# A change to a kernel

A Trainium2 kernel in Tile for eight cores. Each change is traced through the code before it is run; then its result is given, and at the end why.

## The inputs

From the reference program:

~~~python
kernel_name = 'mk_seq_preln_d1_jaxref_r4_7fe4c6'
~~~

The reference program's inputs, by name, type and shape, before any split over the cores:

~~~text
L0_attn_x: bfloat16 [2, 4096, 256]
L0_attn_ln1_g: bfloat16 [256]
L0_attn_ln1_b: bfloat16 [256]
L0_attn_wq: bfloat16 [256, 256]
L0_attn_wk: bfloat16 [256, 256]
L0_attn_wv: bfloat16 [256, 256]
L0_attn_wo: bfloat16 [256, 256]
L0_attn_ln2_g: bfloat16 [256]
L0_attn_ln2_b: bfloat16 [256]
L0_attn_w1: bfloat16 [256, 1024]
L0_attn_w2: bfloat16 [1024, 256]
L0_ffn_CB: bfloat16 [256, 256]
L0_ffn_SCB: bfloat16 [256]
L0_ffn_bias: bfloat16 [256]
~~~

## The kernel

This version passes the check below. Parts that the changes do not touch are left out, as marked.

~~~python
import ml_dtypes
import numpy as np
from concourse import bass, mybir
from concourse.libnrt import ArmIdentity
from concourse.replica_groups import get_dma_mask_from_physical
BF = mybir.dt.bfloat16
F32 = mybir.dt.float32
I8 = mybir.dt.int8
AF = mybir.ActivationFunctionType
OP = mybir.AluOpType
ET = mybir.EngineType
EPS = 1e-5
def input_shard_spec():
    return {"L0_attn_x": ("core_a", ("core_b", "hbm"), None)}
def _target(arm, rank):
    base = arm.logical - arm.logical % 8
    for k in range(128):
        a = ArmIdentity(k, n=128)
        if a.logical == base + rank:
            return a.pa
    raise AssertionError
def _consts():
    ident = np.eye(128, dtype=np.float32)
    p = np.arange(128)
    blk = (p[:, None] // 16 == p[None, :] // 16).astype(np.float32)
    hm = np.zeros((128, 2, 16), np.float32)
    for c in range(2):
        hm[p, c, c * 8 + p // 16] = 1.0
    cen = np.concatenate([ident - 1.0 / 256.0, np.full((128, 128), -1.0 / 256.0, np.float32)], axis=1)
    row = (p[:, None] == 0) * np.ones((1, 128), np.float32)
    return np.concatenate([ident, blk, hm.reshape(128, -1), row, cen], axis=1).astype(ml_dtypes.bfloat16)
def _sel():
    sel = np.zeros((64, 4, 2, 128), np.float32)
    for t in range(4):
        for c in range(2):
            for d in range(128):
                sel[t * 16 + c * 8 + d // 16, t, c, d] = 1.0
    return sel.reshape(64, -1).astype(ml_dtypes.bfloat16)
def kernel(tc, ins, outs):
    nc = tc.nc
    x = ins["L0_attn_x"]
    out = outs[0]
    NT = 8
    CHUNKS = [(0, 1), (1, 1), (2, 2), (4, 2), (6, 1), (7, 1)]
    NCH = len(CHUNKS)
    table = nc.inline_tensor(_consts())
    seltab = nc.inline_tensor(_sel())
    with (
        tc.sbuf_pool(name="const", bufs=1) as cp,
        tc.sbuf_pool(name="act", bufs=1) as ap,
        tc.sbuf_pool(name="work", bufs=4) as wp,
        tc.psum_pool(name="ps", bufs=2) as pp,
        tc.manual_schedule(),
    ):
        def mm_tile(shape, name, dt=F32):
            return pp.tile(shape, dt, name=name, tag="mm", bufs=3)
        def tp_tile(name):
            return pp.tile([128, 1024], BF, name=name, tag="tp", bufs=2)
        def ff_tile(shape, name):
            return pp.tile(shape, F32, name=name, tag="ff", bufs=3)
        kvmine = cp.tile([128, 132], F32, name="kvmine")
        kvall = cp.tile([128, 3, 132], F32, name="kvall")
        kvx = [kvmine[:, 0:128].bitcast(BF)] + [kvall[:, i, 0:128].bitcast(BF) for i in range(3)]
        recv = [cp.tile([128, 7, n, 256], BF, name=f"recv{i}") for i, (t0, n) in enumerate(CHUNKS)]
        xt = ap.tile([128, NT, 256], BF, name="xt")
        xv = x[0].rearrange("(p t) d -> p t d", p=128)
        cb = cp.tile([128, 672], BF, name="cbf")
        row1 = cb[:, 288:416]
        cen = cb[:, 416:672]
        sel = cp.tile([64, 1024], BF, name="sel")
        zsel = ap.tile([128, 2, 16], BF, name="zsel")
        hm = cb[:, 256:288].rearrange("p (c h) -> p c h", c=2)
        ident = cb[:, 0:128]
        blkm = cb[:, 128:256]
        vec = cp.tile([4, 128], BF, name="vec")
        vec2 = cp.tile([6, 128], BF, name="vec2")
        brow = cp.tile([128, 256], BF, name="brow")
        ones = cp.tile([128, 512], BF, name="ones")
        mhalf = cp.tile([128, 16], F32, name="mhalf")
        cst = cp.tile([128, 4], F32, name="cst")
        cols = cp.tile([128, 4], F32, name="cols")
        g2b = cp.tile([128, 4], F32, name="g2b")
        scbs = cp.tile([128, 2], F32, name="scbs")
        mv = ap.tile([128, NT, 2], F32, name="mv1")
        lg = ap.tile([128, NT], F32, name="lg")
        r01 = ap.tile([128, NT], F32, name="r01")
        tw = ap.tile([128, NT], F32, name="tw")
        nmr = ap.tile([128, NT], F32, name="nmr")
        rr = ap.tile([128, NT], F32, name="rr")
        shift = ap.tile([128, NT], F32, name="shift")
        n1 = ap.tile([128, NT, 256], BF, name="n1")
        uT = [ap.tile([128, 1024], BF, name=f"uT{h}") for h in range(2)]
        phk = ap.tile([128, NT, 256], BF, name="phk")
        phq = ap.tile([128, 2, 1024], BF, name="phq")
        phn = ap.tile([128, 2, 1024], BF, name="phn")
        vs = ap.tile([128, NT, 256], BF, name="vs")
        cws = cp.tile([128, 2, 256], BF, name="cws")
        cm_ = cp.tile([128, 2], F32, name="cm_")
        cT = cp.tile([128, 2, 256], BF, name="cT")
        zall = ap.tile([128, 2], F32, name="zall")
        z2 = ap.tile([128, 2], F32, name="z2")
        zblk = ap.tile([128, 2, 128], BF, name="zblk")
        zmb = ap.tile([128, 2, 128], BF, name="zmb")
        Ps = ap.tile([128, 2, 256], BF, name="Ps")
        def loadw(name, kc, n, eng):
            t = cp.tile([128, kc, n], BF, name="w_" + name)
            eng.dma_start(out=t[:], in_=ins[name][:].rearrange("(c p) n -> p c n", p=128))
            return t
        def loadv(v, i, name):
            nc.gpsimd.dma_start(out=v[2 * i:2 * i + 2, :], in_=ins[name][:].rearrange("(c d) -> c d", c=2))
        def stats1(c):
            stats(xt[:, 2 * c:2 * c + 2, :], mv[:, 2 * c:2 * c + 2, :], 2)
        def lnexp(c):
            s = slice(2 * c, 2 * c + 2)
            nc.scalar.activation(lg[:, s], mv[:, s, 1], AF.Ln, bias=cst[:, 0:1], scale=1.0 + EPS)
            nc.scalar.activation(r01[:, s], lg[:, s], AF.Exp, scale=-0.5)
        def norm1(c):
            for t in (2 * c, 2 * c + 1):
                nc.vector.tensor_scalar(n1[:, t, :], xt[:, t, :], mv[:, t, 0:1], r01[:, t:t + 1], op0=OP.subtract, op1=OP.mult)
        tps = {}
        kps = {}
        eks = {}
        def trans1(c):
            tps[c] = [tp_tile("tp"), ff_tile([128, 512], "tq").bitcast(BF)]
            for h in range(2):
                for i in range(2):
                    nc.tensor.transpose(tps[c][h][:, 128 * i:128 * i + 128], n1[:, 2 * c + i, 128 * h:128 * h + 128], ident)
        def evac1(c):
            for h in range(2):
                if h == 1:
                    nc.vector.tensor_scalar(uT[h][:, 256 * c:256 * c + 256], tps[c][h][:, 0:256], cols[:, h:h + 1], cols[:, 2 + h:3 + h], op0=OP.mult, op1=OP.add)
                else:
                    nc.scalar.activation(uT[h][:, 256 * c:256 * c + 256], tps[c][h][:, 0:256], AF.Identity, bias=cols[:, 2 + h:3 + h], scale=cols[:, h:h + 1])
        def kmm1(c, w):
            kps[c] = mm_tile([128, 2, 256], "kp")
            warm(kps[c][:, 0, :], w)
            nc.tensor.matmul(kps[c][:].rearrange("p a b -> p (a b)"), row1, ones[:], start=True, stop=False)
        def kmm(c):
            kp = kps[c]
            for i in range(2):
                for h in range(2):
                    nc.tensor.matmul(kp[:, i, :], uT[h][:, 256 * c + 128 * i:256 * c + 128 * i + 128], wk[:, h, :], start=False, stop=(i == 1 and h == 1))
        def kexp(c):
            eks[c] = wp.tile([128, 2, 256], BF, name="ek")
            nc.scalar.activation(eks[c][:], kps[c][:], AF.Exp, bias=cst[:, 2:3])
        def kphi(c):
            nc.vector.scalar_tensor_tensor(phk[:, 2 * c:2 * c + 2, :], kps[c][:], 1.0, eks[c][:], op0=OP.max, op1=OP.min)
        def gmmt(t):
            for h in range(2):
                nc.tensor.matmul(G[h][:], n1[:, t, 128 * h:128 * h + 128], phk[:, t, :], start=(t == 0), stop=(t == NT - 1))
        qps, eqs = {}, {}
        def qrow(c):
            if c not in qps:
                qps[c] = mm_tile([128, 2, 256], "qp")
            nc.tensor.matmul(qps[c][:].rearrange("p a b -> p (a b)"), row1, ones[:], start=True, stop=False)
        def qmm(c):
            for m in range(2):
                for h in range(2):
                    nc.tensor.matmul(qps[c][:, m, :], wq[:, h, 128 * m:128 * m + 128], uT[h][:, 256 * c:256 * c + 256], start=False, stop=(m == 1 and h == 1))
        def qexp(c):
            eqs[c] = wp.tile([128, 2, 256], BF, name="eq")
            nc.scalar.activation(eqs[c][:], qps[c][:], AF.Exp, bias=cst[:, 2:3])
        def qphi(c):
            nc.vector.scalar_tensor_tensor(phq[:, :, 256 * c:256 * c + 256], qps[c][:], 1.0, eqs[c][:], op0=OP.max, op1=OP.min)
        dps, rds = {}, {}
        def warm(dst, k):
            for _ in range(k):
                nc.tensor.matmul(dst, ones[:, 0:128], ones[:, 0:dst.shape[1]], start=True, stop=True)
        def den0(k):
            t0, n = CHUNKS[k]
            if k not in dps:
                dps[k] = ff_tile([128, 2, 128 * n], "dp")
            for c in range(2):
                nc.tensor.matmul(dps[k][:, c, :], zblk[:, c, :], phq[:, c, 128 * t0:128 * (t0 + n)], start=True, stop=True)
        def den0act(k):
            n = CHUNKS[k][1]
            ld = wp.tile([128, 2, 128 * n], F32, name=f"ld{n}")
            nc.scalar.activation(ld[:], dps[k][:], AF.Ln, bias=cst[:, 1:2])
            rds[k] = ap.tile([128, 2, 128 * n], BF, name=f"rd{k}")
            nc.scalar.activation(rds[k][:], ld[:], AF.Exp, scale=-1.0)
        dht, rTs = {}, {}
        def denh(j):
            dht[j] = ff_tile([128, 4, 16], "dh")
            for i in range(4):
                t = 4 * j + i
                for c in range(2):
                    nc.tensor.matmul(dht[j][:, i, :], phq[:, c, 128 * t:128 * t + 128], zsel[:, c, :], start=(c == 0), stop=(c == 1))
        def denhact(j):
            ld = wp.tile([128, 64], F32, name="ldh")
            nc.scalar.activation(ld[:], dht[j][:].rearrange("p a b -> p (a b)"), AF.Ln, bias=cst[:, 1:2])
            dht[j] = wp.tile([128, 64], BF, name="rdh")
            nc.scalar.activation(dht[j][:], ld[:], AF.Exp, scale=-1.0)
        def denht(j):
            tp = tp_tile("tph")
            nc.tensor.transpose(tp[0:64, 0:128], dht[j][:], ident)
            rTs[j] = ap.tile([64, 128], BF, name=f"rT{j}")
            nc.vector.tensor_copy(rTs[j][:], tp[0:64, 0:128])
        def denb(k):
            t0, n = CHUNKS[k]
            rds[k] = ff_tile([128, 2, 128 * n], "db")
            for c in range(2):
                for i in range(n):
                    j, u = divmod(t0 + i, 4)
                    nc.tensor.matmul(rds[k][:, c, 128 * i:128 * i + 128], sel[:, 256 * u + 128 * c:256 * u + 128 * c + 128], rTs[j][:], start=True, stop=True)
        def denmul(k, pool=False):
            t0, n = CHUNKS[k]
            ts = slice(128 * t0, 128 * (t0 + n))
            (nc.gpsimd if pool else nc.vector).tensor_tensor(phn[:, :, ts], phq[:, :, ts], rds[k][:], op=OP.mult)
        S = [dict() for _ in range(NCH)]
        def stats_a(src, n):
            st = [wp.tile([128, 6], F32, name=f"st{i}") for i in range(n)]
            for i in range(n):
                nc.vector.bn_stats(st[i][:], src[:, i, :])
            return st
        def stats_b(st, dst, n):
            for i in range(n):
                nc.vector.bn_aggr(dst[:, i, :], st[i][:])
        def stats(src, dst, n):
            st = [wp.tile([128, 6], F32, name=f"st{i}") for i in range(n)]
            for i in range(n):
                nc.vector.bn_stats(st[i][:], src[:, i, :])
            for i in range(n):
                nc.vector.bn_aggr(dst[:, i, :], st[i][:])
        def rstd(mv_t, n):
            e = wp.tile([128, n], F32, name=f"e{n}")
            r = wp.tile([128, n], F32, name=f"r{n}")
            nc.gpsimd.tensor_scalar(e[:], mv_t[:, :, 1], EPS, None, op0=OP.add)
            nc.gpsimd.tensor_tensor(r[:], e[:], mhalf[:, 0:n], op=OP.pow)
            return r
        def yalloc(c):
            S[c]["yp"] = mm_tile([128, CHUNKS[c][1], 256], "yp")
        def ymm(c):
            t0, n = CHUNKS[c]
            if "yp" not in S[c]:
                yalloc(c)
            yp = S[c]["yp"]
            for i in range(n):
                t = t0 + i
                for h in range(2):
                    nc.tensor.matmul(yp[:, i, :], phn[:, h, 128 * t:128 * t + 128], Ps[:, h, :], start=(h == 0), stop=(h == 1))
        def x2i(c, i):
            t0, n = CHUNKS[c]
            if "x2" not in S[c]:
                S[c]["x2"] = wp.tile([128, n, 256], BF, name=f"x2_{n}")
                S[c]["m2"] = wp.tile([128, n, 2], F32, name=f"m2_{n}")
            t = t0 + i
            nc.vector.scalar_tensor_tensor(S[c]["x2"][:, i, :], xt[:, t, :], rr[:, t:t + 1], S[c]["yp"][:, i, :], op0=OP.mult, op1=OP.add)
        def x2(c):
            t0, n = CHUNKS[c]
            for i in range(n):
                x2i(c, i)
            stats(S[c]["x2"], S[c]["m2"], n)
        def rstd_act(c):
            n = CHUNKS[c][1]
            e = wp.tile([128, n], F32, name=f"e{n}")
            S[c]["r2"] = r = wp.tile([128, n], F32, name=f"r{n}")
            nc.scalar.activation(e[:], S[c]["m2"][:, :, 1], AF.Ln, bias=cst[:, 3:4])
            nc.scalar.activation(r[:], e[:], AF.Exp, scale=-0.5)
        def rstd2(c):
            S[c]["r2"] = rstd(S[c]["m2"], CHUNKS[c][1])
        def sxadd(c):
            t0, n = CHUNKS[c]
            S[c]["sx"] = sx = wp.tile([128, n, 256], BF, name=f"sx_{n}")
            nc.gpsimd.tensor_tensor(sx[:], S[c]["x2"][:], xt[:, t0:t0 + n, :], op=OP.add)
        def pool2(c):
            if "r2" not in S[c]:
                rstd2(c)
            sxadd(c)
        def norm2(c, pool=False):
            t0, n = CHUNKS[c]
            S[c]["n2"] = n2 = wp.tile([128, n, 256], BF, name=f"n2_{n}")
            for i in range(n):
                (nc.gpsimd if pool else nc.vector).tensor_scalar(n2[:, i, :], S[c]["x2"][:, i, :], S[c]["m2"][:, i, 0:1], S[c]["r2"][:, i:i + 1], op0=OP.subtract, op1=OP.mult)
        def transn(c, key):
            t0, n = CHUNKS[c]
            tp = tp_tile("tpn")
            v = tp[:, 0:256 * n].rearrange("p (h n) -> p h n", h=2)
            S[c]["tp" + key] = v
            for i in range(n):
                for h in range(2):
                    nc.tensor.transpose(v[:, h, 128 * i:128 * i + 128], S[c][key][:, i, 128 * h:128 * h + 128], ident)
        def evach(c, eng="DVE"):
            t0, n = CHUNKS[c]
            S[c]["hT"] = hT = wp.tile([128, 2, 128 * n], BF, name=f"hT_{n}")
            for h in range(2):
                if eng == "DVE":
                    nc.vector.tensor_scalar(hT[:, h, :], S[c]["tpn2"][:, h, :], g2b[:, h:h + 1], g2b[:, 2 + h:3 + h], op0=OP.mult, op1=OP.add)
                else:
                    nc.scalar.activation(hT[:, h, :], S[c]["tpn2"][:, h, :], AF.Identity, bias=g2b[:, 2 + h:3 + h], scale=g2b[:, h:h + 1])
        def groups(c):
            return 2 * CHUNKS[c][1]
        def ff1(c, g):
            t0, n = CHUNKS[c]
            per = 4 // n
            hT = S[c]["hT"]
            if ("fp", g) not in S[c]:
                S[c]["fp", g] = ff_tile([128, per, 128 * n], "fp")
            fp = S[c]["fp", g]
            for j in range(per):
                f = g * per + j
                for h in range(2):
                    nc.tensor.matmul(fp[:, j, :], w1[:, h, 128 * f:128 * f + 128], hT[:, h, :], start=(h == 0), stop=(h == 1))
        def quant(c, g, eng="DVE"):
            t0, n = CHUNKS[c]
            per = 4 // n
            if ("qi", g // 2) not in S[c]:
                S[c]["qi", g // 2] = wp.tile([128, 2 * per, 128 * n], I8, name=f"qi_{n}")
            u = g % 2
            dst = S[c]["qi", g // 2][:, u * per:u * per + per, :]
            if eng == "DVE":
                nc.vector.tensor_scalar(dst, S[c]["fp", g][:], 127.0, -128.0, op0=OP.min, op1=OP.max)
            else:
                nc.scalar.activation(dst, S[c]["fp", g][:], AF.Identity)
        def gelu(c, g2):
            t0, n = CHUNKS[c]
            per = 4 // n
            S[c]["ge", g2] = wp.tile([128, 2 * per, 128 * n], BF, name=f"ge_{n}", bufs=3)
            nc.scalar.activation(S[c]["ge", g2][:], S[c]["qi", g2][:], AF.Gelu_apprx_tanh, scale=0.1)
        def ff2(c, part):
            t0, n = CHUNKS[c]
            if part == 0:
                if "x4p" not in S[c]:
                    S[c]["x4p"] = mm_tile([128, n, 256], "x4p")
                nc.tensor.matmul(S[c]["x4p"][:].rearrange("p a b -> p (a b)"), ident, S[c]["sx"][:].rearrange("p a b -> p (a b)"), start=True, stop=False)
            for f in range(4 * part, 4 * part + 4):
                ge = S[c]["ge", part if n == 2 else 0]
                for i in range(n):
                    nc.tensor.matmul(S[c]["x4p"][:, i, :], ge[:, f % ge.shape[1], 128 * i:128 * i + 128], w2[:, f, :], start=False, stop=(f == 7 and i == n - 1))
        def evac4(c, eng="ACT"):
            t0, n = CHUNKS[c]
            S[c]["x4"] = wp.tile([128, n, 256], BF, name=f"x4_{n}")
            for i in range(n):
                col = shift[:, t0 + i:t0 + i + 1]
                if eng == "ACT":
                    nc.scalar.activation(S[c]["x4"][:, i, :], S[c]["x4p"][:, i, :], AF.Identity, bias=col)
                else:
                    nc.vector.tensor_scalar(S[c]["x4"][:, i, :], S[c]["x4p"][:, i, :], col, None, op0=OP.add)
        def stats4(c):
            t0, n = CHUNKS[c]
            S[c]["m3"] = m3 = wp.tile([128, n, 2], F32, name=f"m3_{n}")
            stats(S[c]["x4"], m3, n)
        def rstd3(c):
            S[c]["r3"] = rstd(S[c]["m3"], CHUNKS[c][1])
        def x4bias(c):
            n = CHUNKS[c][1]
            S[c]["x4b"] = wp.tile([128, n, 256], F32, name=f"x4b_{n}", bufs=3)
            nc.gpsimd.tensor_tensor(S[c]["x4b"][:], S[c]["x4"][:], brow[:].unsqueeze(1).to_broadcast([128, n, 256]), op=OP.add)
        def cpy(eng, dst, src):
            if eng == "ACT":
                nc.scalar.copy(dst, src)
            else:
                nc.vector.tensor_copy(dst, src)
        def evaca(c, eng="ACT"):
            t0, n = CHUNKS[c]
            S[c]["aT"] = aT = wp.tile([128, 2, 128 * n], BF, name=f"aT_{n}")
            cpy(eng, aT[:], S[c]["tpx4"])
        def cbmm(c):
            t0, n = CHUNKS[c]
            if "op" not in S[c]:
                S[c]["op"] = mm_tile([128, n, 256], "op_")
            op_ = S[c]["op"]
            for i in range(n):
                for h in range(2):
                    nc.tensor.matmul(op_[:, i, :], S[c]["aT"][:, h, 128 * i:128 * i + 128], cT[:, h, :], start=(h == 0), stop=(h == 1))
        def evaco(c, i):
            t0, n = CHUNKS[c]
            if "ot" not in S[c]:
                S[c]["ot"] = wp.tile([128, n, 256], BF, name=f"ot_{n}")
            nc.vector.scalar_tensor_tensor(S[c]["ot"][:, i, :], S[c]["op"][:, i, :], S[c]["r3"][:, i:i + 1], S[c]["x4b"][:, i, :], op0=OP.mult, op1=OP.add)
        ov = out[:].rearrange("b s d -> (b s) d").rearrange("(r p t) d -> p r t d", r=8, p=128)
        def send(cc, c):
            t0, n = CHUNKS[c]
            ts = slice(t0, t0 + n)
            ot = S[c]["ot"]
            for arm in tc.SwitchCoreId([ET.Pool, ET.SP], n=128):
                rank = arm.logical % 8
                if rank == 0:
                    cc.wait_inc(cc.sems[1 + c], 3 * 16 + 4 * 8, acquire=[recv[c][:]])
                    nc.sync.dma_start(out=ov[:, 1:8, ts, :], in_=recv[c][:])
                else:
                    pa = _target(arm, 0)
                    mask = get_dma_mask_from_physical(arm.pa.phys, pa.phys)
                    own_sem = {NCH - 2: cc.sems[1 + NCH], NCH - 1: cc.sems[2 + NCH]}.get(c)
                    cc.remote_dma(recv[c][:, rank - 1, :, :], ot[:], remote_sem=cc.sems[1 + c], pid=pa.pnc, routing_id=pa.rid,
                                  dma_engine_mask=mask, local_sem=own_sem)
                    if c == NCH - 1:
                        for k in (NCH - 2, NCH - 1):
                            cc.wait_inc(cc.sems[3 + k], bin(mask).count("1"), acquire_for_writing=[S[k]["ot"][:]], block_collective=True)
        with tc.manual_schedule():
            for i in range(2):
                nc.sync.dma_start(out=xt[:, 2 * i:2 * i + 2, :], in_=xv[:, 2 * i:2 * i + 2, :])
            for i, n in enumerate(("L0_attn_ln1_g", "L0_attn_ln1_b")):
                nc.scalar.dma_start(out=vec[2 * i:2 * i + 2, :], in_=ins[n][:].rearrange("(c d) -> c d", c=2))
            nc.scalar.preload_act_table_set("natural_log_exp_and_others")
            nc.sync.dma_start(out=cb[:], in_=table[:])
            wk = loadw("L0_attn_wk", 2, 256, nc.gpsimd)
# ... lines 397 to 413 left out
            for _ in range(8):
                nc.tensor.matmul(wps[:], ones[:, 0:128], ones[:], start=True, stop=True)
            nc.vector.memset(cst[:, 3:4], EPS)
            A = {}
            sts = {}
            def bn1(t):
                sts[t] = ap.tile([128, 6], F32, name=f"bs{t}")
                nc.vector.bn_stats(sts[t][:], xt[:, t, :])
            def aggr1(c):
                for t in (2 * c, 2 * c + 1):
                    nc.vector.bn_aggr(mv[:, t, :], sts[t][:])
            def ln1(c):
                q = slice(2 * c, 2 * c + 2)
                nc.scalar.activation(lg[:, q], mv[:, q, 1], AF.Ln, bias=cst[:, 0:1], scale=1.0 + EPS)
            def ex1(c):
                q = slice(2 * c, 2 * c + 2)
                nc.scalar.activation(r01[:, q], lg[:, q], AF.Exp, scale=-0.5)
            def nmr1(t):
                nc.gpsimd.tensor_scalar(nmr[:, t:t + 1], mv[:, t, 0:1], r01[:, t:t + 1], -1.0, op0=OP.mult, op1=OP.mult)
            def nrm1(t, eng):
                if eng != "ACT":
                    (nc.gpsimd if eng == "POOL" else nc.vector).tensor_scalar(n1[:, t, :], xt[:, t, :], mv[:, t, 0:1], r01[:, t:t + 1], op0=OP.subtract, op1=OP.mult)
                else:
                    nc.scalar.activation(n1[:, t, :], xt[:, t, :], AF.Identity, bias=nmr[:, t:t + 1], scale=r01[:, t:t + 1])
            def vecT():
                A["vps"] = ff_tile([128, 512], "vps").bitcast(BF)
                nc.tensor.transpose(A["vps"][:, 0:4], vec[:], ident[0:4, 0:4])
            def trn(c, h):
                A["tp", c, h] = tp_tile("tp") if h == 0 else ff_tile([128, 512], "tq").bitcast(BF)
                for i in range(2):
                    nc.tensor.transpose(A["tp", c, h][:, 128 * i:128 * i + 128], n1[:, 2 * c + i, 128 * h:128 * h + 128], ident)
            def evc(c, h, eng):
                dst, src = uT[h][:, 256 * c:256 * c + 256], A["tp", c, h][:, 0:256]
                if eng == "DVE":
                    nc.vector.tensor_scalar(dst, src, cols[:, h:h + 1], cols[:, 2 + h:3 + h], op0=OP.mult, op1=OP.add)
                else:
                    nc.scalar.activation(dst, src, AF.Identity, bias=cols[:, 2 + h:3 + h], scale=cols[:, h:h + 1])
            def kalloc(c):
                kps[c] = mm_tile([128, 2, 256], "kp")
            def krow(c):
                if c not in kps:
                    kalloc(c)
                nc.tensor.matmul(kps[c][:].rearrange("p a b -> p (a b)"), row1, ones[:], start=True, stop=False)
            def qalloc(c):
                qps[c] = mm_tile([128, 2, 256], "qp")
            gn = [0, 0, 0]
            def valloc(c):
                A["vp", c] = ff_tile([128, 2, 256], "vp")
            def vmm(c):
                if ("vp", c) not in A:
                    valloc(c)
                for i in range(2):
                    for h in range(2):
                        nc.tensor.matmul(A["vp", c][:, i, :], uT[h][:, 256 * c + 128 * i:256 * c + 128 * i + 128], wv[:, h, :], start=(h == 0), stop=(h == 1))
            def kvalloc():
                A["kvp"] = ff_tile([128, 2, 128], "kvp")
            def kvm(t):
                for c in range(2):
                    nc.tensor.matmul(A["kvp"][:, c, :], vs[:, t, 128 * c:128 * c + 128], phk[:, t, 128 * c:128 * c + 128], start=(gn[0] == 0), stop=(gn[0] == 2 * NT - 1))
                    gn[0] += 1
            def zalloc():
                A["zp"] = tp_tile("zp").bitcast(F32)
            def zmm(t):
                for h in range(2):
                    nc.tensor.matmul(A["zp"][:, h:h + 1], phk[:, t, 128 * h:128 * h + 128], ones[:, 0:1], start=(gn[2] == 0), stop=(gn[2] == 2 * NT - 1))
                    gn[2] += 1
            def cpy(eng, dst, src):
                if eng == "ACT":
                    nc.scalar.copy(dst, src)
                else:
                    nc.vector.tensor_copy(dst, src)
            def kvmask():
                nc.vector.tensor_tensor(kvx[0].rearrange("p (c n) -> p c n", c=2), A["kvp"][:], blkm.unsqueeze(1).to_broadcast([128, 2, 128]), op=OP.mult)
            def vec2T():
                A["vps2"] = tp_tile("vps2")
                nc.tensor.transpose(A["vps2"][:, 128:134], vec2[:], ident[0:6, 0:6])
            Pp = [None, None]
            def pmm(c, r0, r1):
                if r0 == 0:
                    Pp[c] = ff_tile([128, 256], f"Pp{c}")
                for r in range(r0, r1):
                    nc.tensor.matmul(Pp[c][:], kvx[r][:, 128 * c:128 * c + 128], wo[:, c, :], start=(r == 0), stop=(r == 3))
# ... lines 496 to 558 left out
            kmm(2)
            nc.vector.scalar_tensor_tensor(shift[:], mv[:, :, 0], -1.0, rr[:], op0=OP.mult, op1=OP.mult)
            evc(3, 0, "DVE")
            cpy("ACT", vs[:, 2 * 1:2 * 1 + 2, :], A["vp", 1][:])
            zalloc()
            zmm(0)
# ... lines 565 to 574 left out
            vmm(2)
            cpy("ACT", vs[:, 2 * 3:2 * 3 + 2, :], A["vp", 3][:])
            kphi(3)
            zmm(5)
            zmm(4)
            kvm(3)
            cpy("ACT", vs[:, 2 * 2:2 * 2 + 2, :], A["vp", 2][:])
            kvm(1)
            kvm(2)
# ... lines 584 to 586 left out
            kvm(7)
            nc.vector.tensor_copy(kvmine[:, 128:130], A["zp"][:, 0:2])
            kvm(5)
            kvm(4)
# ... lines 591 to 598 left out
        with cm as cc:
            for arm in tc.SwitchCoreId([ET.Pool], n=128):
                rank = arm.logical % 8
                dsts = []
                for d in (1, 2, 3):
                    pa = _target(arm, rank ^ d)
                    dsts.append(bass.Dst(kvall[:, d - 1, 0:130], rid=pa.rid, pnc=pa.pnc, write_sem=cc.sems[0].sem))
                cc.remote_dma_fused([bass.RemoteDMATransfer(dma_engine_mask=0xFFFF, srcs=[kvmine[:, 0:130]], dsts=dsts)])
            cc.wait_inc(cc.sems[0], 48, acquire=[kvall[:]])
            with tc.manual_schedule():
                def psum_(c, eng="DVE"):
                    cpy(eng, Ps[:, c, :], Pp[c][:])
                pass
            cTr = cp.tile([128, 2, 256], BF, name="cTr")
            X = {}
            def cps_mm():
                X["cps"] = tp_tile("cps")[:, 0:512].rearrange("p (h n) -> p h n", h=2)
                for h in range(2):
                    for k in range(2):
                        nc.tensor.transpose(X["cps"][:, h, 128 * k:128 * k + 128], cws[:, k, 128 * h:128 * h + 128], ident)
            def cen_alloc():
                X["cTp"] = mm_tile([128, 2, 256], "cTp")
            def cen_mm():
                if "cTp" not in X:
                    cen_alloc()
                for h in range(2):
                    nc.tensor.matmul(X["cTp"][:, h, :], cen[:, 0:128], cTr[:, h, :], start=True, stop=False)
                    nc.tensor.matmul(X["cTp"][:, h, :], cen[:, 128:256], cTr[:, 1 - h, :], start=False, stop=True)
            def own(d):
                t0, n = CHUNKS[d]
                nc.sync.dma_start(out=ov[:, 0, t0:t0 + n, :], in_=S[d]["ot"][:])
            def den_alloc(k):
                dps[k] = ff_tile([128, 2, 128 * CHUNKS[k][1]], "dp")
            def fp_alloc(c, g):
                n = CHUNKS[c][1]
                S[c]["fp", g] = ff_tile([128, 4 // n, 128 * n], "fp")
            def x4_alloc(c):
                S[c]["x4p"] = mm_tile([128, CHUNKS[c][1], 256], "x4p")
            def op_alloc(c):
                S[c]["op"] = mm_tile([128, CHUNKS[c][1], 256], "op_")
            lds = {}
            def denln(k):
                n = CHUNKS[k][1]
                lds[k] = wp.tile([128, 2, 128 * n], F32, name=f"ld{n}", bufs=3)
                nc.scalar.activation(lds[k][:], dps[k][:], AF.Ln, bias=cst[:, 1:2])
            def denexp(k):
                n = CHUNKS[k][1]
                rds[k] = ap.tile([128, 2, 128 * n], BF, name=f"rd{k}")
                nc.scalar.activation(rds[k][:], lds[k][:], AF.Exp, scale=-1.0)
            def r3ln(c):
                n = CHUNKS[c][1]
                lds["q", c] = wp.tile([128, n], F32, name=f"e{n}")
                nc.scalar.activation(lds["q", c][:], S[c]["m3"][:, :, 1], AF.Ln, bias=cst[:, 3:4])
            def r3exp(c):
                n = CHUNKS[c][1]
                S[c]["r3"] = wp.tile([128, n], F32, name=f"r{n}")
                nc.scalar.activation(S[c]["r3"][:], lds["q", c][:], AF.Exp, scale=-0.5)
            def r2ln(c):
                n = CHUNKS[c][1]
                lds["r", c] = wp.tile([128, n], F32, name=f"e{n}")
                nc.scalar.activation(lds["r", c][:], S[c]["m2"][:, :, 1], AF.Ln, bias=cst[:, 3:4])
            def r2exp(c):
                n = CHUNKS[c][1]
                S[c]["r2"] = wp.tile([128, n], F32, name=f"r{n}")
                nc.scalar.activation(S[c]["r2"][:], lds["r", c][:], AF.Exp, scale=-0.5)
            qrow(1)
            nc.gpsimd.tensor_scalar(cws[:, 1, :], cw[:, 1, :], scbs[:, 1:1 + 1], None, op0=OP.mult)
            qexp(0)
            qmm(1)
            pmm(0, 0, 1)
            qrow(2)
            qphi(0)
            nc.gpsimd.tensor_scalar(cws[:, 0, :], cw[:, 0, :], scbs[:, 0:0 + 1], None, op0=OP.mult)
            qexp(1)
            qmm(2)
            qphi(1)
            qrow(3)
            qmm(3)
            qexp(2)
            nc.vector.tensor_reduce(z2[:], kvall[:, :, 128:130].rearrange("p r c -> p c r"), op=OP.add, axis=mybir.AxisListType.X)
            pmm(0, 1, 4)
            pmm(1, 0, 1)
            nc.vector.tensor_tensor(zall[:], kvmine[:, 128:130], z2[:], op=OP.add)
            qexp(3)
            nc.vector.tensor_scalar(zblk[:, 0, :], blkm, zall[:, 0:0 + 1], None, op0=OP.mult)
            cps_mm()
            qphi(2)
            nc.vector.tensor_scalar(zblk[:, 1, :], blkm, zall[:, 1:1 + 1], None, op0=OP.mult)
            den0(1)
            psum_(0, "ACT")
            pmm(1, 1, 4)
            cpy("DVE", cTr[:], X["cps"])
            denln(1)
            den0(0)
            psum_(1, "ACT")
            qphi(3)
            denexp(1)
            cen_alloc()
            warm(X["cTp"][:, 0, :], 2)
            cen_mm()
            denln(0)
            denmul(1, True)
            den0(2)
            denexp(0)
            cpy("DVE", cT[:], X["cTp"][:])
            den0(5)
            den0(4)
            denln(2)
            ymm(1)
            denmul(0, True)
            x2i(1, 0)
            denln(4)
            yalloc(0)
            warm(S[0]["yp"][:, 0, :], 2)
            den0(3)
            denexp(2)
            stats(S[1]["x2"], S[1]["m2"], CHUNKS[1][1])
            ymm(0)
            sxadd(1)
            denexp(4)
            x2i(0, 0)
            rstd2(1)
            denln(5)
            denmul(2, False)
            denln(3)
            stats(S[0]["x2"], S[0]["m2"], CHUNKS[0][1])
            yalloc(2)
            warm(S[2]["yp"][:, 0, :], 7)
            ymm(2)
            denmul(4, True)
            denexp(5)
            norm2(1, False)
            r2ln(0)
            denmul(5, True)
            x2i(2, 0)
            denexp(3)
            transn(1, "n2")
            ymm(4)
            x2i(2, 1)
            r2exp(0)
            sxadd(0)
            evach(1, "ACT")
            ymm(5)
            norm2(0, False)
            stats(S[2]["x2"], S[2]["m2"], CHUNKS[2][1])
            denmul(3, True)
            transn(0, "n2")
            nc.scalar.preload_act_table_set("gelu_apprx_tanh_and_others")
            ff1(1, 0)
            evach(0, "DVE")
            ff1(1, 1)
            rstd2(2)
            quant(1, 0, "DVE")
            ymm(3)
            quant(1, 1, "ACT")
            x2i(4, 0)
            ff1(0, 1)
            sxadd(2)
            gelu(1, 0)
            norm2(2, False)
            ff1(0, 0)
            x2i(3, 0)
            transn(2, "n2")
            x2i(3, 1)
            quant(0, 1, "ACT")
            sxadd(4)
            ff2(1, 0)
            evach(2, "DVE")
            quant(0, 0, "ACT")
            sxadd(3)
            ff2(1, 1)
            stats(S[4]["x2"], S[4]["m2"], CHUNKS[4][1])
            gelu(0, 0)
            ff1(2, 3)
            stats(S[3]["x2"], S[3]["m2"], CHUNKS[3][1])
            rstd2(4)
            ff1(2, 1)
            evac4(1, "ACT")
            ff1(2, 0)
            quant(2, 3, "ACT")
            x2i(5, 0)
            rstd2(3)
            norm2(4, False)
            quant(2, 1, "ACT")
            transn(1, "x4")
            ff2(0, 0)
            stats(S[5]["x2"], S[5]["m2"], CHUNKS[5][1])
            quant(2, 0, "ACT")
            x4bias(1)
            norm2(3, False)
            ff2(0, 1)
            evaca(1, "ACT")
            rstd2(5)
            stats4(1)
            gelu(2, 0)
            ff1(2, 2)
            evac4(0, "DVE")
            cbmm(1)
            rstd3(1)
            transn(3, "n2")
            norm2(5, False)
            quant(2, 2, "ACT")
            transn(0, "x4")
            stats4(0)
            ff2(2, 0)
            evach(3, "ACT")
            x4bias(0)
            evaca(0, "DVE")
            evaco(1, 0)
            own(1)
            rstd3(0)
            gelu(2, 1)
            ff1(3, 0)
            sxadd(5)
            ff1(3, 1)
            quant(3, 0, "ACT")
            ff2(2, 1)
            quant(3, 1, "DVE")
            gelu(3, 0)
            ff1(3, 3)
            evac4(2, "DVE")
            ff1(3, 2)
            quant(3, 3, "ACT")
            stats4(2)
            cbmm(0)
            x4bias(2)
            transn(2, "x4")
            quant(3, 2, "ACT")
            transn(4, "n2")
            ff2(3, 0)
            evaca(2, "ACT")
            evaco(0, 0)
            own(0)
            rstd3(2)
            gelu(3, 1)
            evach(4, "DVE")
            cbmm(2)
            send(cc, 0)
            ff2(3, 1)
            send(cc, 1)
            evaco(2, 1)
            evaco(2, 0)
            own(2)
            transn(5, "n2")
            send(cc, 2)
            ff1(4, 1)
            evac4(3, "ACT")
            evach(5, "DVE")
            ff1(4, 0)
            quant(4, 1, "ACT")
            x4bias(3)
            stats4(3)
            transn(3, "x4")
            quant(4, 0, "ACT")
            ff1(5, 0)
            evaca(3, "ACT")
            ff1(5, 1)
            rstd3(3)
            quant(5, 0, "DVE")
            gelu(4, 0)
            cbmm(3)
            evaco(3, 0)
            quant(5, 1, "ACT")
            ff2(4, 0)
            evaco(3, 1)
            own(3)
            gelu(5, 0)
            ff2(4, 1)
            send(cc, 3)
            evac4(4, "ACT")
            ff2(5, 0)
            nc.scalar.preload_act_table_set("natural_log_exp_and_others")
            x4bias(4)
            stats4(4)
            transn(4, "x4")
            ff2(5, 1)
            rstd3(4)
            evaca(4, "DVE")
            cbmm(4)
            evac4(5, "DVE")
            evaco(4, 0)
            own(4)
            x4bias(5)
            transn(5, "x4")
            stats4(5)
            evaca(5, "ACT")
            send(cc, 4)
            cbmm(5)
            r3ln(5)
            r3exp(5)
            evaco(5, 0)
            own(5)
            send(cc, 5)
~~~

## The check

Each version is built for the chip and then run in the instruction-level simulator with its race detector on. The run must end, and the outputs must be finite and agree with the reference within bounds. A version can fail by a data race, a semaphore race, a deadlock, NaN or inf, wrong values, a read of memory that it has not written, or a refusal by the build. The simulator fills memory that was never written with NaN and refuses most reads of bytes that still belong to an earlier tile. Tile gives a tile its slot at its first write; tiles of one tag take their slots in the order in which the code first writes them, while other ready work may be reordered; a deadlock over slots is found when the kernel is built.

## Change 1, to the kernel above

~~~diff
--- before.py
+++ after.py
@@ -41,7 +41,7 @@
     x = ins["L0_attn_x"]
     out = outs[0]
     NT = 8
-    CHUNKS = [(0, 1), (1, 1), (2, 2), (4, 2), (6, 1), (7, 1)]
+    CHUNKS = [(0, 1), (1, 1), (2, 1), (3, 1), (4, 1), (5, 1), (6, 1), (7, 1)]
     NCH = len(CHUNKS)
     table = nc.inline_tensor(_consts())
     seltab = nc.inline_tensor(_sel())
@@ -365,7 +365,7 @@
         def evaco(c, i):
             t0, n = CHUNKS[c]
             if "ot" not in S[c]:
-                S[c]["ot"] = wp.tile([128, n, 256], BF, name=f"ot_{n}")
+                S[c]["ot"] = wp.tile([128, n, 256], BF, name=f"ot_{n}", bufs=8 if n == 1 else 4)
             nc.vector.scalar_tensor_tensor(S[c]["ot"][:, i, :], S[c]["op"][:, i, :], S[c]["r3"][:, i:i + 1], S[c]["x4b"][:, i, :], op0=OP.mult, op1=OP.add)
         ov = out[:].rearrange("b s d -> (b s) d").rearrange("(r p t) d -> p r t d", r=8, p=128)
         def send(cc, c):
@@ -676,216 +676,263 @@
             qmm(3)
             qexp(2)
             nc.vector.tensor_reduce(z2[:], kvall[:, :, 128:130].rearrange("p r c -> p c r"), op=OP.add, axis=mybir.AxisListType.X)
+            nc.vector.tensor_tensor(zall[:], kvmine[:, 128:130], z2[:], op=OP.add)
             pmm(0, 1, 4)
+            nc.vector.tensor_scalar(zblk[:, 0, :], blkm, zall[:, 0:0 + 1], None, op0=OP.mult)
             pmm(1, 0, 1)
-            nc.vector.tensor_tensor(zall[:], kvmine[:, 128:130], z2[:], op=OP.add)
+            nc.vector.tensor_scalar(zblk[:, 1, :], blkm, zall[:, 1:1 + 1], None, op0=OP.mult)
             qexp(3)
-            nc.vector.tensor_scalar(zblk[:, 0, :], blkm, zall[:, 0:0 + 1], None, op0=OP.mult)
             cps_mm()
             qphi(2)
-            nc.vector.tensor_scalar(zblk[:, 1, :], blkm, zall[:, 1:1 + 1], None, op0=OP.mult)
             den0(1)
             psum_(0, "ACT")
             pmm(1, 1, 4)
             cpy("DVE", cTr[:], X["cps"])
             denln(1)
-            den0(0)
+            den0(2)
             psum_(1, "ACT")
             qphi(3)
             denexp(1)
             cen_alloc()
             warm(X["cTp"][:, 0, :], 2)
             cen_mm()
+            denln(2)
+            denmul(1, False)
+            den0(0)
+            den0(6)
+            denexp(2)
+            cpy("DVE", cT[:], X["cTp"][:])
+            ymm(1)
             denln(0)
-            denmul(1, True)
-            den0(2)
+            den0(5)
+            denmul(2, True)
+            x2i(1, 0)
+            denln(6)
+            yalloc(2)
+            warm(S[2]["yp"][:, 0, :], 2)
+            den0(4)
             denexp(0)
-            cpy("DVE", cT[:], X["cTp"][:])
-            den0(5)
-            den0(4)
-            denln(2)
-            ymm(1)
-            denmul(0, True)
-            x2i(1, 0)
+            stats(S[1]["x2"], S[1]["m2"], CHUNKS[1][1])
+            sxadd(1)
+            ymm(2)
             denln(4)
+            den0(3)
+            denmul(0, False)
+            denexp(6)
+            rstd2(1)
+            x2i(2, 0)
             yalloc(0)
             warm(S[0]["yp"][:, 0, :], 2)
-            den0(3)
-            denexp(2)
-            stats(S[1]["x2"], S[1]["m2"], CHUNKS[1][1])
             ymm(0)
-            sxadd(1)
+            denln(3)
+            stats(S[2]["x2"], S[2]["m2"], CHUNKS[2][1])
             denexp(4)
+            sxadd(2)
+            denln(5)
+            norm2(1, False)
+            denexp(3)
             x2i(0, 0)
-            rstd2(1)
-            denln(5)
-            denmul(2, False)
-            denln(3)
+            rstd2(2)
+            yalloc(4)
+            warm(S[4]["yp"][:, 0, :], 6)
+            transn(1, "n2")
+            denexp(5)
+            den0(7)
+            denmul(4, False)
+            evach(1, "ACT")
+            denmul(3, False)
+            warm(S[4]["yp"][:, 0, :], 1)
+            ymm(4)
             stats(S[0]["x2"], S[0]["m2"], CHUNKS[0][1])
-            yalloc(2)
-            warm(S[2]["yp"][:, 0, :], 7)
-            ymm(2)
-            denmul(4, True)
-            denexp(5)
-            norm2(1, False)
+            denmul(6, True)
+            ymm(3)
+            denln(7)
+            norm2(2, False)
+            ff1(1, 0)
+            sxadd(0)
+            x2i(4, 0)
             r2ln(0)
+            denexp(7)
+            transn(2, "n2")
+            x2i(3, 0)
+            ymm(6)
+            r2exp(0)
             denmul(5, True)
-            x2i(2, 0)
-            denexp(3)
-            transn(1, "n2")
-            ymm(4)
-            x2i(2, 1)
-            r2exp(0)
-            sxadd(0)
-            evach(1, "ACT")
+            quant(1, 0, "ACT")
+            ff1(1, 1)
+            norm2(0, False)
+            stats(S[3]["x2"], S[3]["m2"], CHUNKS[3][1])
+            evach(2, "ACT")
+            denmul(7, True)
+            transn(0, "n2")
             ymm(5)
-            norm2(0, False)
-            stats(S[2]["x2"], S[2]["m2"], CHUNKS[2][1])
-            denmul(3, True)
-            transn(0, "n2")
+            quant(1, 1, "DVE")
+            rstd2(3)
             nc.scalar.preload_act_table_set("gelu_apprx_tanh_and_others")
-            ff1(1, 0)
+            ymm(7)
             evach(0, "DVE")
-            ff1(1, 1)
-            rstd2(2)
-            quant(1, 0, "DVE")
-            ymm(3)
-            quant(1, 1, "ACT")
-            x2i(4, 0)
+            ff1(2, 1)
+            sxadd(3)
+            norm2(3, False)
+            ff1(2, 0)
+            quant(2, 1, "DVE")
+            sxadd(4)
+            gelu(1, 0)
             ff1(0, 1)
-            sxadd(2)
-            gelu(1, 0)
-            norm2(2, False)
+            x2i(6, 0)
+            transn(3, "n2")
             ff1(0, 0)
-            x2i(3, 0)
-            transn(2, "n2")
-            x2i(3, 1)
-            quant(0, 1, "ACT")
-            sxadd(4)
+            stats(S[4]["x2"], S[4]["m2"], CHUNKS[4][1])
+            sxadd(6)
+            quant(2, 0, "ACT")
             ff2(1, 0)
-            evach(2, "DVE")
+            stats(S[6]["x2"], S[6]["m2"], CHUNKS[6][1])
+            evach(3, "ACT")
+            rstd2(4)
+            quant(0, 1, "DVE")
+            ff2(1, 1)
+            gelu(2, 0)
+            rstd2(6)
+            norm2(4, False)
+            ff1(3, 0)
+            evac4(1, "DVE")
+            ff1(3, 1)
+            x2i(5, 0)
             quant(0, 0, "ACT")
-            sxadd(3)
-            ff2(1, 1)
-            stats(S[4]["x2"], S[4]["m2"], CHUNKS[4][1])
+            x4bias(1)
+            stats4(1)
+            transn(4, "n2")
+            quant(3, 0, "ACT")
+            transn(1, "x4")
+            ff2(2, 0)
+            sxadd(5)
+            evaca(1, "DVE")
             gelu(0, 0)
-            ff1(2, 3)
-            stats(S[3]["x2"], S[3]["m2"], CHUNKS[3][1])
-            rstd2(4)
-            ff1(2, 1)
-            evac4(1, "ACT")
-            ff1(2, 0)
-            quant(2, 3, "ACT")
-            x2i(5, 0)
-            rstd2(3)
-            norm2(4, False)
-            quant(2, 1, "ACT")
-            transn(1, "x4")
+            x2i(7, 0)
+            ff2(2, 1)
+            rstd3(1)
+            stats(S[5]["x2"], S[5]["m2"], CHUNKS[5][1])
+            cbmm(1)
+            quant(3, 1, "ACT")
             ff2(0, 0)
-            stats(S[5]["x2"], S[5]["m2"], CHUNKS[5][1])
-            quant(2, 0, "ACT")
-            x4bias(1)
-            norm2(3, False)
-            ff2(0, 1)
-            evaca(1, "ACT")
-            rstd2(5)
-            stats4(1)
-            gelu(2, 0)
-            ff1(2, 2)
-            evac4(0, "DVE")
-            cbmm(1)
-            rstd3(1)
-            transn(3, "n2")
-            norm2(5, False)
-            quant(2, 2, "ACT")
-            transn(0, "x4")
-            stats4(0)
-            ff2(2, 0)
-            evach(3, "ACT")
-            x4bias(0)
-            evaca(0, "DVE")
+            sxadd(7)
+            stats(S[7]["x2"], S[7]["m2"], CHUNKS[7][1])
+            evach(4, "ACT")
             evaco(1, 0)
             own(1)
-            rstd3(0)
-            gelu(2, 1)
-            ff1(3, 0)
-            sxadd(5)
-            ff1(3, 1)
-            quant(3, 0, "ACT")
-            ff2(2, 1)
-            quant(3, 1, "DVE")
+            rstd2(5)
+            ff2(0, 1)
             gelu(3, 0)
-            ff1(3, 3)
             evac4(2, "DVE")
-            ff1(3, 2)
-            quant(3, 3, "ACT")
+            ff1(4, 0)
+            evac4(0, "DVE")
+            rstd2(7)
+            transn(2, "x4")
+            norm2(5, False)
+            ff1(4, 1)
+            quant(4, 0, "ACT")
             stats4(2)
-            cbmm(0)
             x4bias(2)
-            transn(2, "x4")
-            quant(3, 2, "ACT")
-            transn(4, "n2")
             ff2(3, 0)
             evaca(2, "ACT")
+            norm2(7, False)
+            quant(4, 1, "ACT")
+            rstd3(2)
+            stats4(0)
+            transn(5, "n2")
+            cbmm(2)
+            gelu(4, 0)
+            evach(5, "DVE")
+            transn(0, "x4")
+            ff2(3, 1)
+            rstd3(0)
+            evaco(2, 0)
+            own(2)
+            ff1(5, 0)
+            evaca(0, "ACT")
+            evac4(3, "DVE")
+            x4bias(0)
+            ff2(4, 0)
+            norm2(6, False)
+            quant(5, 0, "ACT")
+            stats4(3)
+            x4bias(3)
+            transn(6, "n2")
+            cbmm(0)
+            evach(6, "ACT")
+            rstd3(3)
+            transn(3, "x4")
+            ff1(5, 1)
             evaco(0, 0)
             own(0)
-            rstd3(2)
-            gelu(3, 1)
-            evach(4, "DVE")
-            cbmm(2)
+            evaca(3, "ACT")
+            ff2(4, 1)
             send(cc, 0)
-            ff2(3, 1)
+            quant(5, 1, "ACT")
             send(cc, 1)
-            evaco(2, 1)
-            evaco(2, 0)
-            own(2)
-            transn(5, "n2")
+            cbmm(3)
+            evac4(4, "DVE")
+            transn(7, "n2")
+            gelu(5, 0)
+            ff1(6, 0)
             send(cc, 2)
-            ff1(4, 1)
-            evac4(3, "ACT")
-            evach(5, "DVE")
-            ff1(4, 0)
-            quant(4, 1, "ACT")
-            x4bias(3)
-            stats4(3)
-            transn(3, "x4")
-            quant(4, 0, "ACT")
-            ff1(5, 0)
-            evaca(3, "ACT")
-            ff1(5, 1)
-            rstd3(3)
-            quant(5, 0, "DVE")
-            gelu(4, 0)
-            cbmm(3)
             evaco(3, 0)
-            quant(5, 1, "ACT")
-            ff2(4, 0)
-            evaco(3, 1)
             own(3)
-            gelu(5, 0)
-            ff2(4, 1)
+            x4bias(4)
+            transn(4, "x4")
+            stats4(4)
+            ff1(6, 1)
+            evaca(4, "ACT")
             send(cc, 3)
-            evac4(4, "ACT")
+            evach(7, "ACT")
             ff2(5, 0)
-            nc.scalar.preload_act_table_set("natural_log_exp_and_others")
-            x4bias(4)
-            stats4(4)
-            transn(4, "x4")
+            rstd3(4)
+            quant(6, 1, "DVE")
             ff2(5, 1)
-            rstd3(4)
-            evaca(4, "DVE")
+            quant(6, 0, "ACT")
+            ff1(7, 1)
+            gelu(6, 0)
+            evac4(5, "DVE")
+            ff1(7, 0)
+            stats4(5)
+            x4bias(5)
+            transn(5, "x4")
+            quant(7, 1, "ACT")
             cbmm(4)
-            evac4(5, "DVE")
+            quant(7, 0, "DVE")
+            rstd3(5)
+            ff2(6, 0)
+            evaca(5, "ACT")
             evaco(4, 0)
             own(4)
-            x4bias(5)
-            transn(5, "x4")
-            stats4(5)
-            evaca(5, "ACT")
+            gelu(7, 0)
+            cbmm(5)
             send(cc, 4)
-            cbmm(5)
-            r3ln(5)
-            r3exp(5)
+            ff2(6, 1)
             evaco(5, 0)
             own(5)
             send(cc, 5)
+            nc.scalar.preload_act_table_set("natural_log_exp_and_others")
+            evac4(6, "DVE")
+            ff2(7, 0)
+            stats4(6)
+            x4bias(6)
+            transn(6, "x4")
+            ff2(7, 1)
+            evaca(6, "DVE")
+            rstd3(6)
+            cbmm(6)
+            evac4(7, "ACT")
+            x4bias(7)
+            evaco(6, 0)
+            own(6)
+            transn(7, "x4")
+            stats4(7)
+            evaca(7, "ACT")
+            send(cc, 6)
+            cbmm(7)
+            r3ln(7)
+            r3exp(7)
+            evaco(7, 0)
+            own(7)
+            send(cc, 7)
~~~

### Trace

1. The diff, in order.
 - `CHUNKS`: six chunks (two with n=2) become eight with n=1, so NCH is 8. `recv` becomes eight tiles of [128,7,1,256], the same total bytes. Semaphore indices become 1..8 for chunks and 9, 10 for `own_sem`.
 - `ot`: tag `ot_1` gets `bufs=8`.
 - The tail schedule is rewritten. PSUM tags `ff` (3 slots), `mm` (3) and `tp` (2) are reused in a new order. SBUF tags of `wp` (4 slots by default) `x2_1`, `m2_1`, `sx_1`, `n2_1`, `r1`, `e1`, `hT_1`, `qi_1`, `x4_1` each now serve eight chunks instead of four.

2. Are shapes and indices right with n=1? `per = 4 // n` is 4, so groups are g=0,1, `qi` key is 0 and `ge` has 8 columns. `ff2` takes `ge` key 0 and `f % 8`, parts 0 and 1. Every chunk 0..7 has both `ff1`, both `quant`, `gelu(c, 0)` and both `ff2` parts. An [128,4,128] F32 `fp` is 2048 bytes, one bank. These fit.

3. Do semaphore indices line up? `own_sem` gives sems[9] for chunk 6 and sems[10] for chunk 7, and the waits use `cc.sems[3 + k]`, k=6,7, again 9 and 10. The count of `cc.sems` is created in lines left out and is not guessed. Each chunk has its own arrival semaphore; 3*16+4*8 = 80 does not depend on n.

4. Is `ot` safe without a `local_sem` for chunks 0..5? Eight slots for eight chunks means no `ot_1` byte is rewritten, so the unfinished remote reads meet no writer.

5. `ff` slots, in write order: Pp0, Pp1, dp1, dp2, dp0, dp6, dp5, dp4, dp3, dp7. dp2 follows `psum_(0, "ACT")`; dp0 and dp6 follow `denln(1)` and `psum_(1, "ACT")`; dp5 follows `denln(2)`; dp4 `denln(0)`; dp3 `denln(6)`; dp7 `denln(5)`. Next fp(1,0) follows `denln(4)`, and fp(2,1) follows `denln(7)`. The last, fp(7,0), follows `quant(6, 0, "ACT")`. All three-apart readers are written earlier, so this tag closes.

6. `mm` slots: cTp, yp1, yp2, yp0, yp4, yp3, yp6, yp5, yp7, x4p1, x4p2, op1, x4p0, and so on. yp4 takes yp1's slot after `x2i(1, 0)`; x4p1 takes yp6's after `x2i(6, 0)`; op6 takes op5's after `evaco(5, 0)`. No reader is late here.

7. `tp` slots: transn(0,"n2") needs `evach(1, "ACT")`; transn(4,"n2") needs `evach(0, "DVE")`; transn(7,"x4") needs `evaca(5, "ACT")`. All are written before.

8. Are reads of `phq` and `phn` covered? `den0(2)` reads columns 256..383, written by `qphi(1)`; `den0(6)` reads from `qphi(3)`, written before it. Each `ymm(c)` follows its `denmul(c)`. `denmul(..., True)` on Pool reads `phq` and `rds`, both SBUF here because `denexp` puts `rds` in `ap`; GpSimd may not touch PSUM, as the Trainium skill's PSUM page states, and does not.

9. SBUF tags of four. `x2_1` write order is 1,2,0,4,3,6,5,7: x2(3) needs `norm2(1)`/`sxadd(1)`, x2(6) needs chunk 2's, x2(5) needs chunk 0's, x2(7) needs chunk 3's; all precede. `m2_1` (1,2,0,3,4,6,5,7) likewise. For `r1`, `rstd3(2)` finds chunk 1's r3 free after `evaco(1, 0)`, although r2 of chunk 6 is still held for the late `norm2(6)`.

10. `sx_1`: `S[c]["sx"] = sx = wp.tile([128, n, 256], BF, name=f"sx_{n}")` has four slots, and its only reader is the identity matmul in `ff2(c, 0)`. Write order is 1,2,0,3,4,6,5,7. The first four fill the tag. Does the fifth find a slot? `sxadd(4)` stands before `ff2(1, 0)`, the earliest release. Pool must stop there. PE reaches `ff2(1, 0)` through `ff1(0, 1)`, `transn(3, "n2")` and `ff1(0, 0)`, which need `norm2(3)`, `rstd2(3)` and `evach(0)`, all ahead of `sxadd(4)`. So this wait alone can be met.

11. The sixth, `sxadd(6)`, comes next on Pool. The slots then hold sx(2), sx(0), sx(3), sx(4). The earliest release is `ff2(2, 0)`; `ff2(0, 0)`, `ff2(3, 0)` and `ff2(4, 0)` are later still. What must PE do first? In code order after `ff2(1, 0)`: `ff2(1, 1)`, `ff1(3, 0)`, `ff1(3, 1)`, `transn(4, "n2")`, `transn(1, "x4")`, then `ff2(2, 0)`. `transn(4, "n2")` reads n2(4) from `norm2(4, False)` on DVE, which reads `S[4]["r2"]`. That comes from `rstd2(4)`, whose two instructions are `nc.gpsimd...`, written after `sxadd(6)`.

12. So Pool holds `sxadd(6)` for `ff2(2, 0)`; PE holds `ff2(2, 0)` behind `transn(4, "n2")`; that waits through DVE for `rstd2(4)`, behind `sxadd(6)` on Pool. Each queue is in code order under `tc.manual_schedule()`, and MATMULs also start in program order by the TensorE page of the Trainium skill. Could the builder pull `rstd2(4)` ahead? Tags `e1` and `r1` have slots, so a reordering scheduler could escape; the manual schedule argues against that. Before the change, `sx_1` served chunks 1,0,4,5 only, exactly four, so no such wait existed.

13. `ge_1` and `x4b_1` have three slots. `x4bias(3)` follows `evaco(1, 0)`, and `gelu(3, 0)` follows `ff2(1, 1)`. Neither adds a cycle.

14. Weighing: PSUM slots, shapes, operands and semaphores hold on the printed lines. The tag `sx_1` was left at four slots while eight chunks use it, and the order makes a cycle of Pool, PE and DVE. The forecast is a slot deadlock, found at the build, unless work on Pool is reordered around the blocked add.

Verdict before the run: it deadlocks (chance of passing: 27 in 100).

### Result

The version deadlocked.

~~~text
concourse.bass_interp.DeadlockException: Deadlock detected!
Tile sx_1_831 (needed by I-832, InstTensorTensor from kernel.py::264) is waiting for a slot of tag 'sx_1' (without tag= or offset=, a tile's tag is its name) of pool 'work' (bufs=4); all of that tag's slots are held by sx_1_659, sx_1_717, sx_1_785, sx_1_800.
If the tiles on a line above must be live at the same time, raise bufs= for their tag or give some of them another tag.
Core 0, ins I-848, InstTensorScalarPtr from kernel.py::227 deadlocked waiting for instruction I-832, InstTensorTensor from kernel.py::264 to start in instruction I-848
Core 0, ins I-849, InstTensorTensor from kernel.py::228 deadlocked waiting for instruction I-848, InstTensorScalarPtr from kernel.py::227 to complete in instruction I-849
Core 0, ins I-860, InstTensorScalarPtr from kernel.py::227 deadlocked waiting for instruction I-849, InstTensorTensor from kernel.py::228 to start in instruction I-860
Core 0, ins I-860, InstTensorScalarPtr from kernel.py::227 deadlocked waiting for instruction I-848, InstTensorScalarPtr from kernel.py::227 to start in instruction I-860
Core 0, ins I-861, InstTensorTensor from kernel.py::228 deadlocked waiting for instruction I-860, InstTensorScalarPtr from kernel.py::227 to complete in instruction I-861
Core 0, ins I-861, InstTensorTensor from kernel.py::228 deadlocked waiting for instruction I-849, InstTensorTensor from kernel.py::228 to start in instruction I-861
Core 0, ins I-863, InstTensorScalarPtr from kernel.py::273 deadlocked waiting for instruction I-849, InstTensorTensor from kernel.py::228 to complete in instruction I-863
Core 0, ins I-874, InstTensorScalarPtr from kernel.py::337 deadlocked waiting for instruction I-863, InstTensorScalarPtr from kernel.py::273 to start in instruction I-874
Core 0, ins I-886, InstTensorScalarPtr from kernel.py::247 deadlocked waiting for instruction I-874, InstTensorScalarPtr from kernel.py::337 to start in instruction I-886
[cut]
~~~

## Trying a fix

Steps 11 and 12 found it: sx_1_831 is the write of sxadd(6), held by chunks 2, 0, 3 and 4 (659, 717, 785, 800); I-848 is rstd2(4) behind it, I-863 norm2(4). Each chunk's sum needs its own slot, because Pool writes well ahead of ff2.

~~~diff
--- before.py
+++ after.py
@@ -261,5 +261,5 @@
         def sxadd(c):
             t0, n = CHUNKS[c]
-            S[c]["sx"] = sx = wp.tile([128, n, 256], BF, name=f"sx_{n}")
+            S[c]["sx"] = sx = wp.tile([128, n, 256], BF, name=f"sx_{n}", bufs=8 if n == 1 else 4)
             nc.gpsimd.tensor_tensor(sx[:], S[c]["x2"][:], xt[:, t0:t0 + n, :], op=OP.add)
         def pool2(c):
~~~

Eight slots for eight chunks leave no sxadd waiting on ff2, so Pool reaches rstd2(4). The cost is four more slots of 512 bytes per partition, while the n=2 tags are gone. In r1, r2 of chunk 6 lives long, yet at most three slots are held. The other tags' releases precede the writes that need them. The count of cc.sems rests on left-out lines and is the main risk. Chance of passing: 85 in 100.

The patched version passed the check.

The run confirms that separate `sx_1` slots remove the wait on Pool; the patched version was not run on a chip. It cures the fault for the check and gives up four slots of 512 bytes per partition. "Each chunk's sum needs its own slot" claims too much: by the code order five would do, as `sxadd(6)` then waits only for `ff2(1, 0)`. The stated risk about `cc.sems` rested on left-out lines; the pass settles it.

## Why change 1 failed

A tag's live tiles may not exceed its slots when the release depends on work queued behind the blocked write. The message shows the Pool and DVE half of that cycle; the PE half comes from the code order. Before the change only chunks 1, 0, 4 and 5, the ones with n=1, used this tag: four tiles for four slots, so no `sxadd` ever waited for `ff2`.

On a chip. The build stops while the instructions are being ordered, so no program exists and nothing reaches a chip.

The trace in hindsight. Steps 10 to 12, which decided the verdict, hold. Step 12 left open whether `rstd2(4)` could be pulled ahead of the blocked add; the message's "to start in instruction I-848" settles that it was not. Step 3 left the size of `cc.sems` to unseen lines, and the pass of the patched version shows that the count suffices. The same pass bears out the checks of slots and reads in steps 5 to 9 and 13, which the stopped build could not test as a whole.

To carry over. When a re-chunking sends more tiles through one tag, count for each tag how many are live at every new write. If all slots are held, follow the releasing read back along its queue to see whether it needs work issued behind the blocked write.
